# A change to a kernel

A Trainium2 kernel in raw Bass. Each change is traced through the code before it is run; then its result is given, and at the end why.

## The inputs

From the reference program:

~~~python
kernel_name = 'mk_xattn_ffn_d1_seqx_r4_c2f571'
~~~

The reference program's inputs, by name, type and shape:

~~~text
x: float32 [8, 512, 512]
ctx_2048: float32 [8, 64, 512]
itok_Sx4_0_63: int32 [512, 4]
L0_xattn_desc_router: float32 [64, 512]
L0_xattn_W_q: float32 [512, 512]
L0_xattn_b_q: float32 [512]
L0_ffn_Wg: float32 [8, 512]
L0_ffn_W1: float32 [1792, 512]
L0_ffn_W2: float32 [512, 1792]
L0_ffn_W3: float32 [1792, 512]
L0_ffn_A1: float32 [8, 32, 512]
L0_ffn_B1: float32 [8, 1792, 32]
L0_ffn_A2: float32 [8, 32, 1792]
L0_ffn_B2: float32 [8, 512, 32]
L0_ffn_A3: float32 [8, 32, 512]
L0_ffn_B3: float32 [8, 1792, 32]
~~~

## The kernel

This version passes the check below. Parts that the changes do not touch are left out, as marked.

~~~python
import concourse.bass as bass
from concourse import mybir
from contextlib import ExitStack
P = 128
B, S, H, F = 8, 512, 512, 1792
N, TOK = 64, 4
E, R = 8, 32
ER = E * R
KC = H // P
TT = S // P
FC = F // P
AC = ER // P
GROUPS = FC // 2
UPC = 2 * KC * P + 2 * AC * P
DNC = H + ER
WCOLS = UPC + DNC
LORA = 2 * KC * P
SELR = 32
EPS = 1e-5
FAR = 3.0e38
SCALE = float(H) ** -0.5
f32 = mybir.dt.float32
# ... lines 23 to 25 left out
ALU = mybir.AluOpType
ACT = mybir.ActivationFunctionType
def build_front(nc, io, scratch, keep):
    w_scr, x1_scr, xt_scr, sel_scr = scratch
    A13h, A13l, B2h, B2l = keep
    with ExitStack() as ctx:
        def sb(name, shape, dt=f32):
            return ctx.enter_context(nc.sbuf_tensor(name, shape, dt))
        def sem(name):
            return ctx.enter_context(nc.semaphore(name))
# ... lines 36 to 83 left out
        pt = [ctx.enter_context(nc.psum_tensor(f"pt{i}", [P, 512], f32)) for i in range(5)]
        pm = ctx.enter_context(nc.psum_tensor("pm", [P, 512], f32))
        pc = [ctx.enter_context(nc.psum_tensor(f"pc{i}", [P, 512], f32)) for i in range(2)]
# ... lines 87 to 105 left out
        xt_ready = sem("xt_ready")
# ... lines 107 to 119 left out
        NAT = [("W1", 0, H), ("W3", H, H), ("B1", 2 * H, ER), ("B3", 2 * H + ER, ER),
# ... lines 121 to 172 left out
        def _(pool):
            pool.memset(ident[:, :], 0.0).then_inc(consts, 1)
            pool.wait_ge(consts, 1)
            pool.affine_select(out=ident[:, :], in_=ident[:, :], compare_op=ALU.not_equal, fill=1.0,
                               base=0, pattern=[[-1, P]], channel_multiplier=1).then_inc(consts, 1)
            pool.memset(ones_row[:, :], 1.0).then_inc(consts, 1)
            pool.memset(sel[:, :, :], 0.0).then_inc(consts, 1)
            pool.iota(iota_set[:, :], pattern=[[1, N]], base=0, channel_multiplier=0,
                      allow_small_or_imprecise_dtypes=True).then_inc(consts, 1)
            pool.iota(iota_exp[:, :], pattern=[[1, E]], base=0, channel_multiplier=0,
                      allow_small_or_imprecise_dtypes=True).then_inc(consts, 1)
            xr = io["x"].rearrange("b (i p) h -> b p i h", p=P)
            pool.dma_start(x_in[:, :, :], xr[0, :, :, :]).then_inc(x_loaded, 16)
            pool.dma_start(ctx_in[:, :], io["ctx"][0, :, :]).then_inc(ctx_loaded, 16)
            for b in range(B):
                pool.wait_ge(x1_done, TT * (b + 1))
                if b + 1 < B:
                    pool.dma_start(x_in[:, :, :], xr[b + 1, :, :, :]).then_inc(x_loaded, 16)
                    pool.dma_start(ctx_in[:, :], io["ctx"][b + 1, :, :]).then_inc(ctx_loaded, 16)
                pool.dma_start(x1_scr[b, :, :, :], x1[:, :, :]).then_inc(x1_out, 16)
                pool.wait_ge(xt_done, 2 * TT * (b + 1))
                pool.dma_start(xt_scr[b, :, :, :], xt2[:, :, :]).then_inc(xt_out, 16)
                pool.wait_ge(wdt_done, 2 * (b + 1))
                pool.dma_start(sel_scr[b, :, :], sel_t[:, :]).then_inc(sel_out, 16)
            for s, n in ((x1_out, B), (xt_out, B), (sel_out, B), (ws_wrap, 1), (ws_out[0], GROUPS),
                         (ws_out[1], GROUPS)):
                pool.wait_ge(s, 16 * n)
# ... lines 200 to 319 left out
            def root(n):
                act.wait_ge(ve_done, n)
                act.activation(sd[:, :], ve[:, :], ACT.Sqrt).then_inc(sd_done, 1)
# ... lines 323 to 330 left out
            def expo(n, scale):
                act.wait_ge(gap_done, n)
                act.activation(eg[:, :], gap[:, :], ACT.Exp, scale=scale).then_inc(eg_done, 1)
# ... lines 334 to 347 left out
        def _(v):
# ... lines 349 to 423 left out
            for b in range(B):
# ... lines 425 to 433 left out
                link(ins)
                v.tensor_tensor(wd[:, :, :], oh[:, 0, :, :], oh[:, 1, :, :], ALU.add).then_inc(wd_done, 1)
                if b >= 1:
                    v.wait_ge(x1_out, 16 * b)
                for i in range(TT):
                    v.wait_ge(mix_ready, TT * b + i + 1)
                    v.tensor_tensor(x1[:, i, :], pc[i % 2][:, :], x_in[:, i, :], ALU.add).then_inc(x1_done, 1)
                v.wait_ge(x1_done, TT * (b + 1))
                norm(x1, 2 * b + 2)
# ... lines 443 to 449 left out
def build_ffn(nc, out, scratch, keep):
    w_scr, x1_scr, xt_scr, sel_scr = scratch
    A13h, A13l, B2h, B2l = keep
    with ExitStack() as ctx:
        def sb(name, shape, dt=f32):
            return ctx.enter_context(nc.sbuf_tensor(name, shape, dt))
        def sem(name):
            return ctx.enter_context(nc.semaphore(name))
        def pair(name, shape, dt=f32):
            return [sb(f"{name}{j}", shape, dt) for j in range(2)]
        up_raw, dn_raw = pair("up_raw", [P, UPC]), pair("dn_raw", [P, DNC])
        up_hi, up_lo = pair("up_hi", [P, UPC], f32r), pair("up_lo", [P, UPC], f32r)
        dn_hi, dn_lo = pair("dn_hi", [P, DNC], f32r), pair("dn_lo", [P, DNC], f32r)
        xt_raw = sb("xt_raw", [P, KC, S])
        xt_hi = sb("xt_hi", [P, KC, S], f32r)
        xt_lo = sb("xt_lo", [P, KC, S], f32r)
        am_hi = sb("am_hi", [P, 2, 2, AC, S], f32r)
        am_lo = sb("am_lo", [P, 2, 2, AC, S], f32r)
        mask = sb("mask", [P, 3, AC, S])
        rw = sb("rw", [P, 2, S])
        gate0, gate1 = pair("gate0_", [P, S]), pair("gate1_", [P, S])
        pq, sq = pair("pq", [P, S]), pair("sq", [P, S])
        p_hi, p_lo = pair("p_hi", [P, S], f32r), pair("p_lo", [P, S], f32r)
        s_hi, s_lo = pair("s_hi", [P, S], f32r), pair("s_lo", [P, S], f32r)
        credit = sb("credit", [P, 16])
        acc = sb("acc", [P, TT, H])
        g_acc = sb("g_acc", [P, 2, AC, S])
        x1p = [ctx.enter_context(nc.psum_tensor(f"x1p{j}", [P, S], f32)) for j in range(2)]
        x3p = [ctx.enter_context(nc.psum_tensor(f"x3p{j}", [P, S], f32)) for j in range(2)]
        dp = [ctx.enter_context(nc.psum_tensor(f"dp{i}", [P, 512], f32)) for i in range(4)]
        up_in = [sem(f"up_in{j}") for j in range(2)]
        dn_in = [sem(f"dn_in{j}") for j in range(2)]
        up_hi_done = [sem(f"up_hi_done{j}") for j in range(2)]
        dn_hi_done = [sem(f"dn_hi_done{j}") for j in range(2)]
        up_ready = [sem(f"up_ready{j}") for j in range(2)]
        dn_ready = [sem(f"dn_ready{j}") for j in range(2)]
        xt_in, xt_hi_done, xt_ready = sem("xt_in"), sem("xt_hi_done"), sem("xt_split")
        mask_in, acc_in = sem("mask_in"), sem("acc_in")
        dp_ready, dp_free = sem("dp_ready"), sem("dp_free")
        ah_done, al_done = sem("ah_done"), sem("al_done")
        am0, am1 = sem("am0"), sem("am1")
        x1a, x3a, x1b, x3b = sem("x1a"), sem("x3a"), sem("x1b"), sem("x3b")
        silu0, silu1 = sem("silu0"), sem("silu1")
        p_done, q_done, s_done = sem("p_done"), sem("q_done"), sem("s_done")
        ph, sh, pl, sl = sem("ph"), sem("sh"), sem("pl"), sem("sl")
        g_done, gh, gl = sem("g_done"), sem("gh"), sem("gl")
        g_zero, y_out = sem("g_zero"), sem("y_out")
        dve, dve_g = sem("dve2"), sem("dve_g")
        block = ctx.enter_context(nc.Block())
        DPB = 4 + 8 * GROUPS + 4
        MASK_DMAS = 3 * E + 2
        @block.sync
        def _(sp):
            def load(sem_free, need, dst, src, sem_in):
                need = sp.snap(need)
                sp.wait_ge(sem_free, need)
                sp.dma_start(dst, src).then_inc(sem_in, 16)
            sp.dma_start(up_raw[0][:, :], w_scr[0, :, 0:UPC]).then_inc(up_in[0], 16)
            with sp.Fori(0, B) as b:
                load(xt_ready, KC * b + 1, xt_raw[:, :, :], xt_scr[b, :, :, :], xt_in)
                need = sp.snap(AC * b + 1)
                sp.wait_ge(gl, need)
                for m in range(3):
                    for e in range(E):
                        a, r0 = e // (P // R), (e % (P // R)) * R
                        sp.dma_start(mask[r0:r0 + R, m, a, :], sel_scr[b, m * E + e, :].partition_broadcast(R))\
                          .then_inc(mask_in, 16)
                for s in range(2):
                    sp.dma_start(rw[:, s, :], sel_scr[b, 3 * E + s, :].partition_broadcast(P)).then_inc(mask_in, 16)
                load(y_out, 16 * b + 16, acc[:, :, :], x1_scr[b, :, :, :], acc_in)
                with sp.Fori(0, GROUPS) as g:
                    q1 = sp.snap(b * GROUPS + g + 1)
                    load(up_ready[1], q1, up_raw[1][:, :], w_scr[sp.snap(2 * g + 1), :, 0:UPC], up_in[1])
                    for j in range(2):
                        load(dn_ready[j], q1, dn_raw[j][:, :], w_scr[sp.snap(2 * g + j), :, UPC:WCOLS], dn_in[j])
                    load(up_ready[0], q1, up_raw[0][:, :], w_scr[sp.snap(2 * g + 2), :, 0:UPC], up_in[0])
        @block.gpsimd
        def _(pool):
            def up_split(j, n):
                pool.wait_ge(up_hi_done[j], n)
                pool.tensor_tensor(up_lo[j][:, :], up_raw[j][:, :], up_hi[j][:, :].bitcast(f32), ALU.subtract)\
                    .then_inc(up_ready[j], 1)
            def dn_split(j, n):
                pool.wait_ge(dn_hi_done[j], n)
                pool.tensor_tensor(dn_lo[j][:, :], dn_raw[j][:, :], dn_hi[j][:, :].bitcast(f32), ALU.subtract)\
                    .then_inc(dn_ready[j], 1)
            up_split(0, 1)
            with pool.Fori(0, B) as b:
                pool.wait_ge(gl, AC * b + 1)
                pool.wait_ge(mask_in, 16 * MASK_DMAS * (b + 1))
                for t in range(2 * AC):
                    m, a = t // AC, t % AC
                    pool.wait_ge(al_done, b * 2 * AC + (t + 1))
                    for dst, src in ((am_hi, gate0), (am_lo, gate1)):
                        ins = pool.tensor_tensor(dst[:, m, 1, a, :], src[t % 2][:, :], mask[:, 2, a, :], ALU.mult)
                    ins.then_inc(am1, 1)
                pool.memset(g_acc[:, :, :, :], 0.0).then_inc(g_zero, 1)
                with pool.Fori(0, GROUPS) as g:
                    q = b * GROUPS + g
                    up_split(1, q + 1)
                    up_split(0, q + 2)
                    dn_split(0, q + 1)
                    dn_split(1, q + 1)
        @block.scalar
        def _(act):
            def up_split(j, n):
                act.wait_ge(up_in[j], 16 * n)
                act.activation(up_hi[j][:, :], up_raw[j][:, :], ACT.Copy).then_inc(up_hi_done[j], 1)
            def dn_split(j, n):
                act.wait_ge(dn_in[j], 16 * n)
                act.activation(dn_hi[j][:, :], dn_raw[j][:, :], ACT.Copy).then_inc(dn_hi_done[j], 1)
            def group(b, g):
                q = b * GROUPS + g
                n = q * 2
                for j in range(2):
                    act.wait_ge(x1a, n + (j + 1))
                    act.activation(gate0[j][:, :], x1p[j][:, :], ACT.Silu).then_inc(silu0, 1)
                    if j == 0:
                        up_split(1, q + 1)
                    act.wait_ge(x1b, n + (j + 1))
                    act.activation(gate1[j][:, :], x1p[j][:, :], ACT.Silu).then_inc(silu1, 1)
                    if j == 0:
                        act.wait_ge(dp_ready, b * DPB + g * 8 + 4)
                    act.wait_ge(p_done, n + (j + 1))
                    act.activation(p_hi[j][:, :], pq[j][:, :], ACT.Copy).then_inc(ph, 1)
                    act.wait_ge(s_done, n + (j + 1))
                    act.activation(s_hi[j][:, :], sq[j][:, :], ACT.Copy).then_inc(sh, 1)
                    if j == 0:
                        up_split(0, q + 2)
                        dn_split(0, q + 1)
                        dn_split(1, q + 1)
            up_split(0, 1)
            with act.Fori(0, B) as b:
                act.wait_ge(xt_in, 16 * (b + 1))
                for k in range(KC):
                    act.activation(xt_hi[:, k, :], xt_raw[:, k, :], ACT.Copy).then_inc(xt_hi_done, 1)
                for t in range(2 * AC):
                    act.wait_ge(dp_ready, b * DPB + (t + 1))
                    if t >= 2:
                        act.wait_ge(am0, b * 2 * AC + (t - 1))
                        act.wait_ge(am1, b * 2 * AC + (t - 1))
                    act.activation(gate0[t % 2][:, :].bitcast(f32r), dp[t][:, :], ACT.Copy).then_inc(ah_done, 1)
                act.wait_ge(am1, 2 * AC * (b + 1))
                with act.Fori(0, GROUPS) as g:
                    group(b, g)
                for a in range(AC):
                    act.wait_ge(g_done, b * AC + (a + 1))
                    act.activation((p_hi, s_hi)[a][0][:, :], g_acc[:, 0, a, :], ACT.Copy).then_inc(gh, 1)
                act.wait_ge(dp_free, b * DPB + (DPB + 4))
                act.dma_start(out[b, :, :].rearrange("(i p) h -> p i h", p=P), acc[:, :, :]).then_inc(y_out, 16)
            act.wait_ge(y_out, 16 * B + 16)
        @block.vector
        def _(v):
            v.memset(credit[:, 0:1], 0.0).then_inc(dp_free, 4)
            v.memset(credit[:, 1:2], 0.0).then_inc(silu1, 2)
            v.memset(credit[:, 2:3], 0.0).then_inc(q_done, 2)
            v.memset(credit[:, 3:4], 0.0).then_inc(up_ready[1], 1)
            v.memset(credit[:, 4:5], 0.0).then_inc(dn_ready[0], 1)
            v.memset(credit[:, 5:6], 0.0).then_inc(dn_ready[1], 1)
            v.memset(credit[:, 6:7], 0.0).then_inc(gl, 1)
            v.memset(credit[:, 7:8], 0.0).then_inc(xt_ready, 1)
            v.memset(credit[:, 8:9], 0.0).then_inc(y_out, 16)
            def down_adds(b, g):
                v.wait_ge(g_zero, b + 1)
                v.wait_ge(acc_in, 16 * (b + 1))
                for t in range(8):
                    v.wait_ge(dp_ready, b * DPB + g * 8 + (4 + t + 1))
                    to = acc[:, t, :] if t < TT else g_acc[:, (t - TT) // AC, (t - TT) % AC, :]
                    v.tensor_tensor(to, dp[t % 4][:, :], to, ALU.add).then_inc(dp_free, 1)
            def group(b, g, down):
                n = b * FC + g * 2
                for j in range(2):
                    v.wait_ge(silu0, n + (j + 1))
                    v.tensor_tensor(gate0[j][:, :], gate0[j][:, :], rw[:, 0, :], ALU.mult).then_inc(dve, 1)
                    v.wait_ge(dve, n * 2 + (2 * j + 1))
                    v.wait_ge(x3a, n + (j + 1))
                    v.tensor_tensor(pq[j][:, :], x3p[j][:, :], gate0[j][:, :], ALU.mult).then_inc(p_done, 1)
                    if down and j == 0:
                        down_adds(b, g - 1)
                    v.wait_ge(silu1, n + (j + 3))
                    v.tensor_tensor(gate1[j][:, :], gate1[j][:, :], rw[:, 1, :], ALU.mult).then_inc(dve, 1)
                    v.wait_ge(dve, n * 2 + (2 * j + 2))
                    v.wait_ge(x3b, n + (j + 1))
                    v.tensor_tensor(sq[j][:, :], x3p[j][:, :], gate1[j][:, :], ALU.mult).then_inc(q_done, 1)
                    v.wait_ge(q_done, n + (j + 3))
                    v.tensor_tensor(sq[j][:, :], sq[j][:, :], pq[j][:, :], ALU.add).then_inc(s_done, 1)
                    v.wait_ge(ph, n + (j + 1))
                    v.tensor_tensor(p_lo[j][:, :], pq[j][:, :], p_hi[j][:, :].bitcast(f32), ALU.subtract)\
                     .then_inc(pl, 1)
                    v.wait_ge(sh, n + (j + 1))
                    v.tensor_tensor(s_lo[j][:, :], sq[j][:, :], s_hi[j][:, :].bitcast(f32), ALU.subtract)\
                     .then_inc(sl, 1)
            with v.Fori(0, B) as b:
                for k in range(KC):
                    v.wait_ge(xt_hi_done, b * KC + (k + 1))
                    v.tensor_tensor(xt_lo[:, k, :], xt_raw[:, k, :], xt_hi[:, k, :].bitcast(f32), ALU.subtract)\
                     .then_inc(xt_ready, 1)
                v.wait_ge(mask_in, 16 * MASK_DMAS * (b + 1))
                for t in range(2 * AC):
                    m, a = t // AC, t % AC
                    v.wait_ge(ah_done, b * 2 * AC + (t + 1))
                    v.tensor_tensor(gate1[t % 2][:, :].bitcast(f32r), dp[t][:, :], gate0[t % 2][:, :], ALU.subtract)\
                     .then_inc(dp_free, 1)
                    v.tensor_tensor(am_hi[:, m, 0, a, :], gate0[t % 2][:, :], mask[:, 0, a, :], ALU.mult)\
                     .then_inc(al_done, 1)
                    v.wait_ge(al_done, b * 2 * AC + (t + 1))
                    v.tensor_tensor(am_lo[:, m, 0, a, :], gate1[t % 2][:, :], mask[:, 0, a, :], ALU.mult)\
                     .then_inc(am0, 1)
                group(b, 0, False)
                with v.Fori(1, GROUPS) as g:
                    group(b, g, True)
                down_adds(b, GROUPS - 1)
                v.wait_ge(dp_free, b * DPB + (4 + 4 + 8 * GROUPS))
                for a in range(AC):
                    v.tensor_tensor(g_acc[:, 0, a, :], g_acc[:, 0, a, :], mask[:, 1, a, :], ALU.mult)
                    ins = v.tensor_tensor(g_acc[:, 1, a, :], g_acc[:, 1, a, :], mask[:, 2, a, :], ALU.mult)
                ins.then_inc(dve_g, 1)
                v.wait_ge(dve_g, b + 1)
                for a in range(AC):
                    v.tensor_tensor(g_acc[:, 0, a, :], g_acc[:, 0, a, :], g_acc[:, 1, a, :], ALU.subtract)\
                     .then_inc(g_done, 1)
                for a in range(AC):
                    v.wait_ge(gh, b * AC + (a + 1))
                    ins = v.tensor_tensor((p_lo, s_lo)[a][0][:, :], g_acc[:, 0, a, :],
                                          (p_hi, s_hi)[a][0][:, :].bitcast(f32), ALU.subtract).then_inc(gl, 1)
                for i in range(TT):
                    v.wait_ge(dp_ready, b * DPB + (DPB - TT + i + 1))
                    v.tensor_tensor(acc[:, i, :], dp[i][:, :], acc[:, i, :], ALU.add).then_inc(dp_free, 1)
        @block.tensor
        def _(pe):
            def product(dst, pairs, start, stop, group_open=False):
                for x, (lh, ll, rh, rl) in enumerate(pairs):
                    for y, (lhs, rhs) in enumerate(((lh, rh), (lh, rl), (ll, rh))):
                        mm = pe.matmul(dst, lhs, rhs, start=start and x == 0 and y == 0,
                                       stop=stop and x == len(pairs) - 1 and y == 2, skip_group_check=True)
                return mm
            def base(j, m):
                at = m * KC * P
                return [(up_hi[j][:, at + k * P:at + (k + 1) * P], up_lo[j][:, at + k * P:at + (k + 1) * P],
                         xt_hi[:, k, :], xt_lo[:, k, :]) for k in range(KC)]
            def lora(j, m, s):
                at = LORA + m * AC * P
                return [(up_hi[j][:, at + a * P:at + (a + 1) * P], up_lo[j][:, at + a * P:at + (a + 1) * P],
                         am_hi[:, m, s, a, :], am_lo[:, m, s, a, :]) for a in range(AC)]
            def down(b, g):
                q = b * GROUPS + g
                pe.wait_ge(sl, q * 2 + 2)
                for j in range(2):
                    pe.wait_ge(dn_ready[j], q + 2)
                for t in range(8):
                    pe.wait_ge(dp_free, b * DPB + g * 8 + (4 + t + 1))
                    pairs = []
                    for j in range(2):
                        if t < TT:
                            c = slice(t * P, (t + 1) * P)
                            pairs.append((s_hi[j][:, c], s_lo[j][:, c], dn_hi[j][:, 0:H], dn_lo[j][:, 0:H]))
                        else:
                            a = (t - TT) % AC
                            c = slice(H + a * P, H + (a + 1) * P)
                            hi, lo = (s_hi, s_lo) if t < TT + AC else (p_hi, p_lo)
                            pairs.append((dn_hi[j][:, c], dn_lo[j][:, c], hi[j][:, :], lo[j][:, :]))
                    mm = product(dp[t % 4][:, :], pairs, True, True)
                    mm.then_inc(dp_ready, 1)
            def group(b, g, with_down):
                q = b * GROUPS + g
                n = q * 2
                for j in range(2):
                    first = isinstance(g, int) and j == 0
                    pe.wait_ge(up_ready[j], q + (1 + j))
                    pe.wait_ge(silu1, n + (j + 1))
                    product(x1p[j][:, :], base(j, 0), True, False)
                    if first:
                        pe.wait_ge(am0, b * 2 * AC + AC)
                    product(x1p[j][:, :], lora(j, 0, 0), False, True).then_inc(x1a, 1)
                    pe.wait_ge(q_done, n + (j + 1))
                    product(x3p[j][:, :], base(j, 1), True, False)
                    if first:
                        pe.wait_ge(am0, b * 2 * AC + 2 * AC)
                    product(x3p[j][:, :], lora(j, 1, 0), False, True).then_inc(x3a, 1)
                    if with_down and j == 0:
                        down(b, g - 1)
                    pe.wait_ge(silu0, n + (j + 1))
                    if first:
                        pe.wait_ge(am1, b * 2 * AC + 2 * AC)
                    product(x1p[j][:, :], lora(j, 0, 1), False, True).then_inc(x1b, 1)
                    pe.wait_ge(p_done, n + (j + 1))
                    product(x3p[j][:, :], lora(j, 1, 1), False, True).then_inc(x3b, 1)
            with pe.Fori(0, B) as b:
                for t in range(2 * AC):
                    m, a = t // AC, t % AC
                    if t == 0:
                        pe.wait_ge(xt_ready, b * KC + (KC + 1))
                    pe.wait_ge(dp_free, b * DPB + (t + 1))
                    c = slice(a * P, (a + 1) * P)
                    product(dp[t][:, :], [(A13h[:, m, k, c], A13l[:, m, k, c], xt_hi[:, k, :], xt_lo[:, k, :])
                                          for k in range(KC)], True, True).then_inc(dp_ready, 1)
                group(b, 0, False)
                with pe.Fori(1, GROUPS) as g:
                    group(b, g, True)
                down(b, GROUPS - 1)
                pe.wait_ge(gl, AC * b + (AC + 1))
                for i in range(TT):
                    pe.wait_ge(dp_free, b * DPB + (DPB - TT + i + 1))
                    c = slice(i * P, (i + 1) * P)
                    product(dp[i][:, :], [(hi[0][:, c], lo[0][:, c], B2h[:, a, :], B2l[:, a, :])
                                          for a, (hi, lo) in enumerate(((p_hi, p_lo), (s_hi, s_lo)))],
                            True, True).then_inc(dp_ready, 1)
def build(nc, io, out):
    def dram(name, shape):
        return nc.dram_tensor(name, shape, f32, kind="Internal").ap()
    scratch = (dram("w_scr", (FC + 1, P, WCOLS)), dram("x1_scr", (B, P, TT, H)),
               dram("xt_scr", (B, P, KC, S)), dram("sel_scr", (B, SELR, S)))
    with (nc.sbuf_tensor("A13h", [P, 2, KC, ER], f32r) as A13h, nc.sbuf_tensor("A13l", [P, 2, KC, ER], f32r) as A13l,
          nc.sbuf_tensor("B2h", [P, AC, H], f32r) as B2h, nc.sbuf_tensor("B2l", [P, AC, H], f32r) as B2l):
        keep = (A13h, A13l, B2h, B2l)
        build_front(nc, io, scratch, keep)
        build_ffn(nc, out, scratch, keep)
_INS = {"x": "x", "ctx_2048": "ctx", "itok_Sx4_0_63": "tok", "L0_xattn_desc_router": "desc", "L0_xattn_W_q": "W_q",
# ... lines 768 to 770 left out
def kernel(**inputs):
# ... lines 772 to 777 left out
    for name, short in _INS.items():
        a = _np.ascontiguousarray(inputs[name])
        arrays[f"in_{name}"] = a
        io[short] = nc.dram_tensor(f"in_{name}", a.shape, _mybir.dt.from_np(a.dtype), kind="ExternalInput").ap()
    out = nc.dram_tensor("out_0", (B, S, H), _mybir.dt.float32, kind="ExternalOutput").ap()
# ... lines 783 to 786 left out
~~~

## The check

Each version is built for the chip and then run in the instruction-level simulator with its race detector on. The run must end, and the outputs must be finite and agree with the reference within bounds. A version can fail by a data race, a semaphore race, a deadlock, NaN or inf, wrong values, a read of memory that it has not written, or a refusal by the build. The simulator fills memory that was never written with NaN and refuses most reads of bytes that still belong to an earlier tile.

## Change 1, to the kernel above

~~~diff
--- before.py
+++ after.py
@@ -465,12 +465,14 @@
         xt_lo = sb("xt_lo", [P, KC, S], f32r)
         am_hi = sb("am_hi", [P, 2, 2, AC, S], f32r)
         am_lo = sb("am_lo", [P, 2, 2, AC, S], f32r)
-        mask = sb("mask", [P, 3, AC, S])
+        mask_a = sb("mask_a", [P, 2, AC, S])
+        mask_g = sb("mask_g", [P, 2, AC, S])
         rw = sb("rw", [P, 2, S])
         gate0, gate1 = pair("gate0_", [P, S]), pair("gate1_", [P, S])
         pq, sq = pair("pq", [P, S]), pair("sq", [P, S])
         p_hi, p_lo = pair("p_hi", [P, S], f32r), pair("p_lo", [P, S], f32r)
         s_hi, s_lo = pair("s_hi", [P, S], f32r), pair("s_lo", [P, S], f32r)
+        g_hi, g_lo = p_hi, p_lo
         credit = sb("credit", [P, 16])
         acc = sb("acc", [P, TT, H])
         g_acc = sb("g_acc", [P, 2, AC, S])
@@ -483,46 +485,80 @@
         dn_hi_done = [sem(f"dn_hi_done{j}") for j in range(2)]
         up_ready = [sem(f"up_ready{j}") for j in range(2)]
         dn_ready = [sem(f"dn_ready{j}") for j in range(2)]
-        xt_in, xt_hi_done, xt_ready = sem("xt_in"), sem("xt_hi_done"), sem("xt_split")
-        mask_in, acc_in = sem("mask_in"), sem("acc_in")
+        xt_in, xt_hi_done, xt_ready = sem("xt_in"), sem("xt_hi_done"), sem("xt_ready")
+        rw_in, mask_a_in, mask_g_in, acc_in = sem("rw_in"), sem("mask_a_in"), sem("mask_g_in"), sem("acc_in")
         dp_ready, dp_free = sem("dp_ready"), sem("dp_free")
         ah_done, al_done = sem("ah_done"), sem("al_done")
         am0, am1 = sem("am0"), sem("am1")
         x1a, x3a, x1b, x3b = sem("x1a"), sem("x3a"), sem("x1b"), sem("x3b")
         silu0, silu1 = sem("silu0"), sem("silu1")
         p_done, q_done, s_done = sem("p_done"), sem("q_done"), sem("s_done")
-        ph, sh, pl, sl = sem("ph"), sem("sh"), sem("pl"), sem("sl")
+        ph, sh, sl = sem("ph"), sem("sh"), sem("sl")
         g_done, gh, gl = sem("g_done"), sem("gh"), sem("gl")
         g_zero, y_out = sem("g_zero"), sem("y_out")
-        dve, dve_g = sem("dve2"), sem("dve_g")
+        gate, g_prod = sem("gate"), sem("g_prod")
         block = ctx.enter_context(nc.Block())
-        DPB = 4 + 8 * GROUPS + 4
-        MASK_DMAS = 3 * E + 2
+        DPB = 8 * GROUPS + 4
+        def dp_base(b, g, last=False):
+            late = isinstance(g, int) and g == GROUPS - 1 and not last
+            return b * DPB + g * 8 + (8 if late else 4)
+        def blocks(eng, body):
+            with eng.Fori(0, B - 1) as b:
+                body(b, False)
+            body(B - 1, True)
+        def pairs_of_chunks(eng, group, b, last):
+            group(b, 0, last)
+            with eng.Fori(1, GROUPS - 1) as g:
+                group(b, g, last)
+            group(b, GROUPS - 1, last)
         @block.sync
         def _(sp):
+            def val(x):
+                return x if isinstance(x, int) else sp.snap(x)
             def load(sem_free, need, dst, src, sem_in):
-                need = sp.snap(need)
+                need = val(need)
                 sp.wait_ge(sem_free, need)
                 sp.dma_start(dst, src).then_inc(sem_in, 16)
-            sp.dma_start(up_raw[0][:, :], w_scr[0, :, 0:UPC]).then_inc(up_in[0], 16)
-            with sp.Fori(0, B) as b:
-                load(xt_ready, KC * b + 1, xt_raw[:, :, :], xt_scr[b, :, :, :], xt_in)
-                need = sp.snap(AC * b + 1)
-                sp.wait_ge(gl, need)
-                for m in range(3):
+            def load_masks(dst, which, b, sem_in):
+                for s, m in enumerate(which):
                     for e in range(E):
                         a, r0 = e // (P // R), (e % (P // R)) * R
-                        sp.dma_start(mask[r0:r0 + R, m, a, :], sel_scr[b, m * E + e, :].partition_broadcast(R))\
-                          .then_inc(mask_in, 16)
+                        sp.dma_start(dst[r0:r0 + R, s, a, :], sel_scr[b, m * E + e, :].partition_broadcast(R))\
+                          .then_inc(sem_in, 16)
+            def load_rw(b):
                 for s in range(2):
-                    sp.dma_start(rw[:, s, :], sel_scr[b, 3 * E + s, :].partition_broadcast(P)).then_inc(mask_in, 16)
+                    sp.dma_start(rw[:, s, :], sel_scr[b, 3 * E + s, :].partition_broadcast(P)).then_inc(rw_in, 16)
+            def group(b, g):
+                q1 = val(b * GROUPS + g + 1)
+                load(up_ready[1], q1, up_raw[1][:, :], w_scr[val(2 * g + 1), :, 0:UPC], up_in[1])
+                for j in range(2):
+                    load(dn_ready[j], q1, dn_raw[j][:, :], w_scr[val(2 * g + j), :, UPC:WCOLS], dn_in[j])
+                load(up_ready[0], q1, up_raw[0][:, :], w_scr[val(2 * g + 2), :, 0:UPC], up_in[0])
+            def body(b, last):
+                group(b, 0)
+                need = val(AC * b + 1)
+                sp.wait_ge(gl, need)
+                load_masks(mask_g, (1, 2), b, mask_g_in)
                 load(y_out, 16 * b + 16, acc[:, :, :], x1_scr[b, :, :, :], acc_in)
-                with sp.Fori(0, GROUPS) as g:
-                    q1 = sp.snap(b * GROUPS + g + 1)
-                    load(up_ready[1], q1, up_raw[1][:, :], w_scr[sp.snap(2 * g + 1), :, 0:UPC], up_in[1])
-                    for j in range(2):
-                        load(dn_ready[j], q1, dn_raw[j][:, :], w_scr[sp.snap(2 * g + j), :, UPC:WCOLS], dn_in[j])
-                    load(up_ready[0], q1, up_raw[0][:, :], w_scr[sp.snap(2 * g + 2), :, 0:UPC], up_in[0])
+                if not last:
+                    load(xt_ready, KC * b + (KC + 1), xt_raw[:, :, :], xt_scr[val(b + 1), :, :, :], xt_in)
+                    need0, need1 = val(2 * AC * b + 2 * AC), val(2 * AC * b + (2 * AC + 1))
+                    nxt = val(b + 1)
+                    sp.wait_ge(am0, need0)
+                    sp.wait_ge(am1, need1)
+                    load_masks(mask_a, (0, 2), nxt, mask_a_in)
+                with sp.Fori(1, GROUPS) as g:
+                    group(b, g)
+                if not last:
+                    nxt = val(b + 1)
+                    need = val(FC * b + (FC + 2))
+                    sp.wait_ge(q_done, need)
+                    load_rw(nxt)
+            sp.dma_start(xt_raw[:, :, :], xt_scr[0, :, :, :]).then_inc(xt_in, 16)
+            sp.dma_start(up_raw[0][:, :], w_scr[0, :, 0:UPC]).then_inc(up_in[0], 16)
+            load_masks(mask_a, (0, 2), 0, mask_a_in)
+            load_rw(0)
+            blocks(sp, body)
         @block.gpsimd
         def _(pool):
             def up_split(j, n):
@@ -533,23 +569,26 @@
                 pool.wait_ge(dn_hi_done[j], n)
                 pool.tensor_tensor(dn_lo[j][:, :], dn_raw[j][:, :], dn_hi[j][:, :].bitcast(f32), ALU.subtract)\
                     .then_inc(dn_ready[j], 1)
-            up_split(0, 1)
-            with pool.Fori(0, B) as b:
-                pool.wait_ge(gl, AC * b + 1)
-                pool.wait_ge(mask_in, 16 * MASK_DMAS * (b + 1))
+            def masked(b):
+                pool.wait_ge(mask_a_in, 32 * E * (b + 1))
                 for t in range(2 * AC):
                     m, a = t // AC, t % AC
                     pool.wait_ge(al_done, b * 2 * AC + (t + 1))
                     for dst, src in ((am_hi, gate0), (am_lo, gate1)):
-                        ins = pool.tensor_tensor(dst[:, m, 1, a, :], src[t % 2][:, :], mask[:, 2, a, :], ALU.mult)
+                        ins = pool.tensor_tensor(dst[:, m, 1, a, :], src[t % 2][:, :], mask_a[:, 1, a, :], ALU.mult)
                     ins.then_inc(am1, 1)
-                pool.memset(g_acc[:, :, :, :], 0.0).then_inc(g_zero, 1)
+            def body(b, last):
                 with pool.Fori(0, GROUPS) as g:
                     q = b * GROUPS + g
                     up_split(1, q + 1)
                     up_split(0, q + 2)
                     dn_split(0, q + 1)
                     dn_split(1, q + 1)
+                if not last:
+                    masked(b + 1)
+            up_split(0, 1)
+            masked(0)
+            blocks(pool, body)
         @block.scalar
         def _(act):
             def up_split(j, n):
@@ -558,14 +597,29 @@
             def dn_split(j, n):
                 act.wait_ge(dn_in[j], 16 * n)
                 act.activation(dn_hi[j][:, :], dn_raw[j][:, :], ACT.Copy).then_inc(dn_hi_done[j], 1)
-            def group(b, g):
+            def xt_split(b):
+                act.wait_ge(xt_in, 16 * (b + 1))
+                for k in range(KC):
+                    act.activation(xt_hi[:, k, :], xt_raw[:, k, :], ACT.Copy).then_inc(xt_hi_done, 1)
+            def a_split(b, at):
+                for t in range(2 * AC):
+                    act.wait_ge(dp_ready, at + (t + 1))
+                    if t >= 2:
+                        act.wait_ge(am0, b * 2 * AC + (t - 1))
+                        act.wait_ge(am1, b * 2 * AC + t)
+                    act.activation(gate0[t % 2][:, :].bitcast(f32r), dp[t][:, :], ACT.Copy).then_inc(ah_done, 1)
+            def group(b, g, last):
                 q = b * GROUPS + g
                 n = q * 2
+                final = isinstance(g, int) and g == GROUPS - 1
                 for j in range(2):
                     act.wait_ge(x1a, n + (j + 1))
                     act.activation(gate0[j][:, :], x1p[j][:, :], ACT.Silu).then_inc(silu0, 1)
                     if j == 0:
                         up_split(1, q + 1)
+                    elif final and not last:
+                        act.wait_ge(x3a, n + 2)
+                        xt_split(b + 1)
                     act.wait_ge(x1b, n + (j + 1))
                     act.activation(gate1[j][:, :], x1p[j][:, :], ACT.Silu).then_inc(silu1, 1)
                     if j == 0:
@@ -578,110 +632,118 @@
                         up_split(0, q + 2)
                         dn_split(0, q + 1)
                         dn_split(1, q + 1)
-            up_split(0, 1)
-            with act.Fori(0, B) as b:
-                act.wait_ge(xt_in, 16 * (b + 1))
-                for k in range(KC):
-                    act.activation(xt_hi[:, k, :], xt_raw[:, k, :], ACT.Copy).then_inc(xt_hi_done, 1)
-                for t in range(2 * AC):
-                    act.wait_ge(dp_ready, b * DPB + (t + 1))
-                    if t >= 2:
-                        act.wait_ge(am0, b * 2 * AC + (t - 1))
-                        act.wait_ge(am1, b * 2 * AC + (t - 1))
-                    act.activation(gate0[t % 2][:, :].bitcast(f32r), dp[t][:, :], ACT.Copy).then_inc(ah_done, 1)
-                act.wait_ge(am1, 2 * AC * (b + 1))
-                with act.Fori(0, GROUPS) as g:
-                    group(b, g)
+            def body(b, last):
+                act.wait_ge(am1, 2 * AC * b + (2 * AC + 1))
+                pairs_of_chunks(act, group, b, last)
+                if not last:
+                    a_split(b + 1, b * DPB + (DPB - 8))
                 for a in range(AC):
                     act.wait_ge(g_done, b * AC + (a + 1))
-                    act.activation((p_hi, s_hi)[a][0][:, :], g_acc[:, 0, a, :], ACT.Copy).then_inc(gh, 1)
-                act.wait_ge(dp_free, b * DPB + (DPB + 4))
+                    act.activation(g_hi[a][:, :], g_acc[:, 0, a, :], ACT.Copy).then_inc(gh, 1)
+                act.wait_ge(dp_free, dp_base(b, GROUPS - 1, last) + 12)
                 act.dma_start(out[b, :, :].rearrange("(i p) h -> p i h", p=P), acc[:, :, :]).then_inc(y_out, 16)
+            up_split(0, 1)
+            xt_split(0)
+            a_split(0, 0)
+            blocks(act, body)
             act.wait_ge(y_out, 16 * B + 16)
         @block.vector
         def _(v):
-            v.memset(credit[:, 0:1], 0.0).then_inc(dp_free, 4)
-            v.memset(credit[:, 1:2], 0.0).then_inc(silu1, 2)
-            v.memset(credit[:, 2:3], 0.0).then_inc(q_done, 2)
-            v.memset(credit[:, 3:4], 0.0).then_inc(up_ready[1], 1)
-            v.memset(credit[:, 4:5], 0.0).then_inc(dn_ready[0], 1)
-            v.memset(credit[:, 5:6], 0.0).then_inc(dn_ready[1], 1)
-            v.memset(credit[:, 6:7], 0.0).then_inc(gl, 1)
-            v.memset(credit[:, 7:8], 0.0).then_inc(xt_ready, 1)
-            v.memset(credit[:, 8:9], 0.0).then_inc(y_out, 16)
-            def down_adds(b, g):
-                v.wait_ge(g_zero, b + 1)
-                v.wait_ge(acc_in, 16 * (b + 1))
-                for t in range(8):
-                    v.wait_ge(dp_ready, b * DPB + g * 8 + (4 + t + 1))
-                    to = acc[:, t, :] if t < TT else g_acc[:, (t - TT) // AC, (t - TT) % AC, :]
-                    v.tensor_tensor(to, dp[t % 4][:, :], to, ALU.add).then_inc(dp_free, 1)
-            def group(b, g, down):
+            for x, (s, n) in enumerate(((dp_free, 4), (silu1, 2), (q_done, 2), (up_ready[1], 1), (dn_ready[0], 1),
+                                        (dn_ready[1], 1), (gl, 1), (xt_ready, 1), (am1, 1), (y_out, 16))):
+                v.memset(credit[:, x:x + 1], 0.0).then_inc(s, n)
+            def zero_g():
+                v.memset(g_acc[:, :, :, :], 0.0).then_inc(g_zero, 1)
+            def xt_split(b):
+                for k in range(KC):
+                    v.wait_ge(xt_hi_done, b * KC + (k + 1))
+                    v.tensor_tensor(xt_lo[:, k, :], xt_raw[:, k, :], xt_hi[:, k, :].bitcast(f32), ALU.subtract)\
+                     .then_inc(xt_ready, 1)
+            def masked(b):
+                v.wait_ge(mask_a_in, 32 * E * (b + 1))
+                for t in range(2 * AC):
+                    m, a = t // AC, t % AC
+                    v.wait_ge(ah_done, b * 2 * AC + (t + 1))
+                    v.tensor_tensor(gate1[t % 2][:, :].bitcast(f32r), dp[t][:, :], gate0[t % 2][:, :], ALU.subtract)\
+                     .then_inc(dp_free, 1)
+                    v.tensor_tensor(am_hi[:, m, 0, a, :], gate0[t % 2][:, :], mask_a[:, 0, a, :], ALU.mult)\
+                     .then_inc(al_done, 1)
+                    v.wait_ge(al_done, b * 2 * AC + (t + 1))
+                    v.tensor_tensor(am_lo[:, m, 0, a, :], gate1[t % 2][:, :], mask_a[:, 0, a, :], ALU.mult)\
+                     .then_inc(am0, 1)
+            def g_adds(at):
+                for t in range(2 * AC):
+                    v.wait_ge(dp_ready, at + (t + 1))
+                    to = g_acc[:, t // AC, t % AC, :]
+                    v.tensor_tensor(to, dp[t][:, :], to, ALU.add).then_inc(dp_free, 1)
+            def out_adds(at):
+                for i in range(TT):
+                    v.wait_ge(dp_ready, at + (2 * AC + i + 1))
+                    v.tensor_tensor(acc[:, i, :], dp[i][:, :], acc[:, i, :], ALU.add).then_inc(dp_free, 1)
+            def group(b, g, last):
                 n = b * FC + g * 2
+                final = isinstance(g, int) and g == GROUPS - 1
                 for j in range(2):
                     v.wait_ge(silu0, n + (j + 1))
-                    v.tensor_tensor(gate0[j][:, :], gate0[j][:, :], rw[:, 0, :], ALU.mult).then_inc(dve, 1)
-                    v.wait_ge(dve, n * 2 + (2 * j + 1))
+                    v.tensor_tensor(gate0[j][:, :], gate0[j][:, :], rw[:, 0, :], ALU.mult).then_inc(gate, 1)
+                    v.wait_ge(gate, n * 2 + (2 * j + 1))
                     v.wait_ge(x3a, n + (j + 1))
                     v.tensor_tensor(pq[j][:, :], x3p[j][:, :], gate0[j][:, :], ALU.mult).then_inc(p_done, 1)
-                    if down and j == 0:
-                        down_adds(b, g - 1)
+                    if j == 0 and not (isinstance(g, int) and g == 0):
+                        v.wait_ge(g_zero, b + 1)
+                        v.wait_ge(acc_in, 16 * (b + 1))
+                        g_adds(b * DPB + g * 8 - 4)
+                        out_adds(b * DPB + g * 8 - 4)
+                    if j == 1 and final and not last:
+                        xt_split(b + 1)
                     v.wait_ge(silu1, n + (j + 3))
-                    v.tensor_tensor(gate1[j][:, :], gate1[j][:, :], rw[:, 1, :], ALU.mult).then_inc(dve, 1)
-                    v.wait_ge(dve, n * 2 + (2 * j + 2))
+                    v.tensor_tensor(gate1[j][:, :], gate1[j][:, :], rw[:, 1, :], ALU.mult).then_inc(gate, 1)
+                    v.wait_ge(gate, n * 2 + (2 * j + 2))
                     v.wait_ge(x3b, n + (j + 1))
                     v.tensor_tensor(sq[j][:, :], x3p[j][:, :], gate1[j][:, :], ALU.mult).then_inc(q_done, 1)
                     v.wait_ge(q_done, n + (j + 3))
                     v.tensor_tensor(sq[j][:, :], sq[j][:, :], pq[j][:, :], ALU.add).then_inc(s_done, 1)
                     v.wait_ge(ph, n + (j + 1))
-                    v.tensor_tensor(p_lo[j][:, :], pq[j][:, :], p_hi[j][:, :].bitcast(f32), ALU.subtract)\
-                     .then_inc(pl, 1)
+                    v.tensor_tensor(p_lo[j][:, :], pq[j][:, :], p_hi[j][:, :].bitcast(f32), ALU.subtract)
                     v.wait_ge(sh, n + (j + 1))
                     v.tensor_tensor(s_lo[j][:, :], sq[j][:, :], s_hi[j][:, :].bitcast(f32), ALU.subtract)\
                      .then_inc(sl, 1)
-            with v.Fori(0, B) as b:
-                for k in range(KC):
-                    v.wait_ge(xt_hi_done, b * KC + (k + 1))
-                    v.tensor_tensor(xt_lo[:, k, :], xt_raw[:, k, :], xt_hi[:, k, :].bitcast(f32), ALU.subtract)\
-                     .then_inc(xt_ready, 1)
-                v.wait_ge(mask_in, 16 * MASK_DMAS * (b + 1))
-                for t in range(2 * AC):
-                    m, a = t // AC, t % AC
-                    v.wait_ge(ah_done, b * 2 * AC + (t + 1))
-                    v.tensor_tensor(gate1[t % 2][:, :].bitcast(f32r), dp[t][:, :], gate0[t % 2][:, :], ALU.subtract)\
-                     .then_inc(dp_free, 1)
-                    v.tensor_tensor(am_hi[:, m, 0, a, :], gate0[t % 2][:, :], mask[:, 0, a, :], ALU.mult)\
-                     .then_inc(al_done, 1)
-                    v.wait_ge(al_done, b * 2 * AC + (t + 1))
-                    v.tensor_tensor(am_lo[:, m, 0, a, :], gate1[t % 2][:, :], mask[:, 0, a, :], ALU.mult)\
-                     .then_inc(am0, 1)
-                group(b, 0, False)
-                with v.Fori(1, GROUPS) as g:
-                    group(b, g, True)
-                down_adds(b, GROUPS - 1)
-                v.wait_ge(dp_free, b * DPB + (4 + 4 + 8 * GROUPS))
+            def body(b, last):
+                v.wait_ge(rw_in, 32 * (b + 1))
+                pairs_of_chunks(v, group, b, last)
+                if not last:
+                    masked(b + 1)
+                at = dp_base(b, GROUPS - 1, last)
+                g_adds(at)
+                v.wait_ge(mask_g_in, 32 * E * (b + 1))
+                v.wait_ge(dp_free, at + 8)
                 for a in range(AC):
-                    v.tensor_tensor(g_acc[:, 0, a, :], g_acc[:, 0, a, :], mask[:, 1, a, :], ALU.mult)
-                    ins = v.tensor_tensor(g_acc[:, 1, a, :], g_acc[:, 1, a, :], mask[:, 2, a, :], ALU.mult)
-                ins.then_inc(dve_g, 1)
-                v.wait_ge(dve_g, b + 1)
+                    v.tensor_tensor(g_acc[:, 0, a, :], g_acc[:, 0, a, :], mask_g[:, 0, a, :], ALU.mult)
+                    v.tensor_tensor(g_acc[:, 1, a, :], g_acc[:, 1, a, :], mask_g[:, 1, a, :], ALU.mult)\
+                     .then_inc(g_prod, 1)
                 for a in range(AC):
+                    v.wait_ge(g_prod, b * AC + (a + 1))
                     v.tensor_tensor(g_acc[:, 0, a, :], g_acc[:, 0, a, :], g_acc[:, 1, a, :], ALU.subtract)\
                      .then_inc(g_done, 1)
                 for a in range(AC):
                     v.wait_ge(gh, b * AC + (a + 1))
-                    ins = v.tensor_tensor((p_lo, s_lo)[a][0][:, :], g_acc[:, 0, a, :],
-                                          (p_hi, s_hi)[a][0][:, :].bitcast(f32), ALU.subtract).then_inc(gl, 1)
-                for i in range(TT):
-                    v.wait_ge(dp_ready, b * DPB + (DPB - TT + i + 1))
-                    v.tensor_tensor(acc[:, i, :], dp[i][:, :], acc[:, i, :], ALU.add).then_inc(dp_free, 1)
+                    v.tensor_tensor(g_lo[a][:, :], g_acc[:, 0, a, :], g_hi[a][:, :].bitcast(f32), ALU.subtract)\
+                     .then_inc(gl, 1)
+                out_adds(at)
+                if not last:
+                    v.wait_ge(gl, AC * b + (AC + 1))
+                    zero_g()
+            zero_g()
+            xt_split(0)
+            masked(0)
+            blocks(v, body)
         @block.tensor
         def _(pe):
-            def product(dst, pairs, start, stop, group_open=False):
-                for x, (lh, ll, rh, rl) in enumerate(pairs):
+            def product(dst, operands, start, stop):
+                for x, (lh, ll, rh, rl) in enumerate(operands):
                     for y, (lhs, rhs) in enumerate(((lh, rh), (lh, rl), (ll, rh))):
                         mm = pe.matmul(dst, lhs, rhs, start=start and x == 0 and y == 0,
-                                       stop=stop and x == len(pairs) - 1 and y == 2, skip_group_check=True)
+                                       stop=stop and x == len(operands) - 1 and y == 2, skip_group_check=True)
                 return mm
             def base(j, m):
                 at = m * KC * P
@@ -691,69 +753,68 @@
                 at = LORA + m * AC * P
                 return [(up_hi[j][:, at + a * P:at + (a + 1) * P], up_lo[j][:, at + a * P:at + (a + 1) * P],
                          am_hi[:, m, s, a, :], am_lo[:, m, s, a, :]) for a in range(AC)]
-            def down(b, g):
+            def a_tiles(b, at):
+                for t in range(2 * AC):
+                    m, a = t // AC, t % AC
+                    pe.wait_ge(dp_free, at + (t + 1))
+                    c = slice(a * P, (a + 1) * P)
+                    for k in range(KC):
+                        if t == 0:
+                            pe.wait_ge(xt_ready, b * KC + (k + 2))
+                        mm = product(dp[t][:, :], [(A13h[:, m, k, c], A13l[:, m, k, c], xt_hi[:, k, :],
+                                                    xt_lo[:, k, :])], k == 0, k == KC - 1)
+                    mm.then_inc(dp_ready, 1)
+            def down(b, g, at, finish=False):
                 q = b * GROUPS + g
-                pe.wait_ge(sl, q * 2 + 2)
                 for j in range(2):
                     pe.wait_ge(dn_ready[j], q + 2)
-                for t in range(8):
-                    pe.wait_ge(dp_free, b * DPB + g * 8 + (4 + t + 1))
-                    pairs = []
-                    for j in range(2):
-                        if t < TT:
-                            c = slice(t * P, (t + 1) * P)
-                            pairs.append((s_hi[j][:, c], s_lo[j][:, c], dn_hi[j][:, 0:H], dn_lo[j][:, 0:H]))
-                        else:
-                            a = (t - TT) % AC
-                            c = slice(H + a * P, H + (a + 1) * P)
-                            hi, lo = (s_hi, s_lo) if t < TT + AC else (p_hi, p_lo)
-                            pairs.append((dn_hi[j][:, c], dn_lo[j][:, c], hi[j][:, :], lo[j][:, :]))
-                    mm = product(dp[t % 4][:, :], pairs, True, True)
-                    mm.then_inc(dp_ready, 1)
-            def group(b, g, with_down):
+                pe.wait_ge(sl, q * 2 + 2)
+                for t in range(2 * AC):
+                    pe.wait_ge(dp_free, at + (t + 1))
+                    c = slice(H + (t % AC) * P, H + (t % AC + 1) * P)
+                    hi, lo = (s_hi, s_lo) if t < AC else (p_hi, p_lo)
+                    product(dp[t][:, :], [(dn_hi[j][:, c], dn_lo[j][:, c], hi[j][:, :], lo[j][:, :])
+                                          for j in range(2)], True, True).then_inc(dp_ready, 1)
+                for i in range(TT):
+                    pe.wait_ge(dp_free, at + (2 * AC + i + 1))
+                    c = slice(i * P, (i + 1) * P)
+                    mm = product(dp[i][:, :], [(s_hi[j][:, c], s_lo[j][:, c], dn_hi[j][:, 0:H], dn_lo[j][:, 0:H])
+                                               for j in range(2)], True, not finish)
+                    if not finish:
+                        mm.then_inc(dp_ready, 1)
+                if finish:
+                    pe.wait_ge(gl, AC * b + (AC + 1))
+                    for i in range(TT):
+                        c = slice(i * P, (i + 1) * P)
+                        product(dp[i][:, :], [(g_hi[a][:, c], g_lo[a][:, c], B2h[:, a, :], B2l[:, a, :])
+                                              for a in range(AC)], False, True).then_inc(dp_ready, 1)
+            def group(b, g, last):
                 q = b * GROUPS + g
                 n = q * 2
+                opening = isinstance(g, int) and g == 0
                 for j in range(2):
-                    first = isinstance(g, int) and j == 0
                     pe.wait_ge(up_ready[j], q + (1 + j))
                     pe.wait_ge(silu1, n + (j + 1))
-                    product(x1p[j][:, :], base(j, 0), True, False)
-                    if first:
-                        pe.wait_ge(am0, b * 2 * AC + AC)
-                    product(x1p[j][:, :], lora(j, 0, 0), False, True).then_inc(x1a, 1)
+                    if opening and j == 0:
+                        pe.wait_ge(am0, b * 2 * AC + 2 * AC)
+                    product(x1p[j][:, :], base(j, 0) + lora(j, 0, 0), True, True).then_inc(x1a, 1)
                     pe.wait_ge(q_done, n + (j + 1))
-                    product(x3p[j][:, :], base(j, 1), True, False)
-                    if first:
-                        pe.wait_ge(am0, b * 2 * AC + 2 * AC)
-                    product(x3p[j][:, :], lora(j, 1, 0), False, True).then_inc(x3a, 1)
-                    if with_down and j == 0:
-                        down(b, g - 1)
+                    product(x3p[j][:, :], base(j, 1) + lora(j, 1, 0), True, True).then_inc(x3a, 1)
+                    if j == 0 and not opening:
+                        down(b, g - 1, b * DPB + g * 8 - 4)
                     pe.wait_ge(silu0, n + (j + 1))
-                    if first:
-                        pe.wait_ge(am1, b * 2 * AC + 2 * AC)
+                    if opening and j == 0:
+                        pe.wait_ge(am1, b * 2 * AC + (2 * AC + 1))
                     product(x1p[j][:, :], lora(j, 0, 1), False, True).then_inc(x1b, 1)
                     pe.wait_ge(p_done, n + (j + 1))
                     product(x3p[j][:, :], lora(j, 1, 1), False, True).then_inc(x3b, 1)
-            with pe.Fori(0, B) as b:
-                for t in range(2 * AC):
-                    m, a = t // AC, t % AC
-                    if t == 0:
-                        pe.wait_ge(xt_ready, b * KC + (KC + 1))
-                    pe.wait_ge(dp_free, b * DPB + (t + 1))
-                    c = slice(a * P, (a + 1) * P)
-                    product(dp[t][:, :], [(A13h[:, m, k, c], A13l[:, m, k, c], xt_hi[:, k, :], xt_lo[:, k, :])
-                                          for k in range(KC)], True, True).then_inc(dp_ready, 1)
-                group(b, 0, False)
-                with pe.Fori(1, GROUPS) as g:
-                    group(b, g, True)
-                down(b, GROUPS - 1)
-                pe.wait_ge(gl, AC * b + (AC + 1))
-                for i in range(TT):
-                    pe.wait_ge(dp_free, b * DPB + (DPB - TT + i + 1))
-                    c = slice(i * P, (i + 1) * P)
-                    product(dp[i][:, :], [(hi[0][:, c], lo[0][:, c], B2h[:, a, :], B2l[:, a, :])
-                                          for a, (hi, lo) in enumerate(((p_hi, p_lo), (s_hi, s_lo)))],
-                            True, True).then_inc(dp_ready, 1)
+            def body(b, last):
+                pairs_of_chunks(pe, group, b, last)
+                if not last:
+                    a_tiles(b + 1, b * DPB + (DPB - 8))
+                down(b, GROUPS - 1, dp_base(b, GROUPS - 1, last), finish=True)
+            a_tiles(0, 0)
+            blocks(pe, body)
 def build(nc, io, out):
     def dram(name, shape):
         return nc.dram_tensor(name, shape, f32, kind="Internal").ap()
~~~

### Trace

1. Hunks in order.
   - Buffers: `mask` [P,3,AC,S] becomes `mask_a` and `mask_g`, each [P,2,AC,S]. `g_hi, g_lo = p_hi, p_lo` are aliases.
   - Semaphores: `mask_in` splits into `rw_in`, `mask_a_in`, `mask_g_in`. `pl`, `dve`, `dve_g` go; `gate`, `g_prod` come; the string "xt_split" becomes "xt_ready". `DPB` loses 4.
   - sync: the next block's xt, masks and rw are prefetched.
   - gpsimd: `masked` moves to the block end; the g_acc memset leaves.
   - scalar: `xt_split` goes into the last group, `a_split` after it.
   - vector: credits loop with `am1` added, `zero_g`, `g_adds`, `out_adds`.
   - tensor: `a_tiles` for b+1 before the last `down`, whose output tiles stay open for the B2 product.

2. Space, in bytes per partition, with UPC=1536, DNC=768.
   - Kept A13/B2 24576; up 36864; dn 18432; xt 24576; am 32768: 137216.
   - Masks 16384, rw 4096, gates 8192, pq/sq 8192, p/s splits 16384, credit 64, acc and g_acc 16384: 69696.
   - The total is 206912. The Trainium skill gives about 208 KiB, so about 5,900 remain.
   - PSUM stays at 2+2+4 = 8 banks.

3. Do the dp tile numbers still agree? GROUPS=7, DPB=60.
   - Block 0: `a_tiles(0,0)` takes 0..3. `down(g-1)` at `g*8 - 4` takes 4..11 for g=1 and 44..51 for g=6.
   - `a_tiles(1, 52)` takes 52..55. `dp_base` with late gives 56, so 56..63. Block 1's first down is at 64. These join exactly.
   - In block 7 nothing is prefetched: `dp_base` gives 420+52=472..479, after 44..51 of that block.
   - The finish issues 4 g tiles and 4 output increments, 8 in all; the first half of each output tile increments nothing (`if not finish`).

4. Can TensorE overwrite a bank still being read?
   - The credit is 4, so `dp_free >= at+t+1` means at+t-3 tiles were freed, the previous user of bank t.
   - For output tile i, `at + (2*AC+i+1)` requires g tile i to be added. The B2 half goes to the same open bank with start False, and VectorE reads only after `dp_ready` at+5+i.
   - Each of the four open groups has its own bank, so no `first_mm` clears another's bits, by the Trainium skill's PSUM page.

5. Does `g_hi` = `p_hi` destroy live operands?
   - Tiles t=2,3 of the last down read `p_hi[0]` and `p_hi[1]`. ScalarE writes `g_hi[a]` after `g_done`, which follows `g_adds` having waited `dp_ready` at+4, so both reads are over.
   - The output half reads only `s_hi/s_lo`, which the aliases no longer touch.
   - In the next block, ScalarE waits `dp_ready >= b*DPB + 4` (64 for b=1) before `p_hi[0]`. That equals the end of tile 63, so the B2 products have finished. VectorE's `p_lo` follows `ph`. This stays ordered.

6. xt prefetch: is `xt_raw` or `xt_hi` replaced early?
   - sync waits `xt_ready >= KC*b + 5`, the credit plus four `xt_lo` splits of block b, each after `xt_hi_done`.
   - ScalarE rewrites `xt_hi` in the last group only after `x3a, n + 2`, the last base product. VectorE writes `xt_lo` after `xt_hi_done`.
   - `a_tiles` waits `b*KC + (k+2)`: 2, 3, 4, 5 for b=0.

7. The am1 counts with a credit: for t=2, `am1 >= b*4 + 2` means one pool tile done, so `gate0[0]` is free; `am0 >= 1` covers VectorE. At t=3, 3 and 2. Pool's first increment follows `al_done`, which VectorE raises after the credit memset, so the two incrementers are ordered. PE and ScalarE wait 4b+5, the full block.

8. Are am tiles and gates replaced while used?
   - VectorE's `masked(b+1)` comes after its `x3b` wait n+2, the last lora read. Pool's writes follow `al_done`.
   - ScalarE's t=0,1 writes to gate0 come after the group's `p_done` waits. VectorE's gate1 write at t>=2 follows `ah_done`, which followed ScalarE's `am1` wait for t-2.
   - The next Silu into gate0 follows `am1 >= 4b+5`, and the Silu into gate1 follows `x1b`, behind PE's `am0` wait.

9. Masks and rw.
   - Two masks times E=8 DMAs times 16 is 256 = 32*E.
   - `mask_a` reloads after `am0` 4b+4 and `am1` 4b+5. `mask_g` reloads after `gl >= AC*b+1`, all previous products done.
   - `mask_g` holds rows 1 and 2, matching the old factors; `mask_a` holds 0 and 2.
   - `rw` reloads after `q_done >= 14b+16`, all sq products of the block plus the credit 2. VectorE waits `rw_in` 32(b+1).

10. g_acc on VectorE.
   - The memset moves to VectorE. `zero_g` after block b waits `gl >= 2b+3`; each `gl` follows `gh`, so ScalarE's reads are done.
   - Group 1 waits `g_zero >= b+1`. Consecutive adds to one tile are ordered through `dp_ready`, whose producer waited `dp_free`.
   - The products wait `dp_free at+8`, all g adds finished. The subtraction waits `g_prod` a+1, covering both products of a by the one in-order VectorE queue.
   - The dropped `pl` had no waiter; `sl` follows `p_lo` on that queue.

11. Deadlock over a block boundary?
   - sync issues `group(b,0)` before waiting on `gl` and `y_out` of block b-1. `dn_ready` 7b+1 and `up_ready[0]` 7b+1 come from block b-1's last group.
   - xt for b+1 is loaded before groups 1..6, so ScalarE's in-group split is fed.
   - ScalarE blocks on `x3a n+2`, which needs only `q_done n+2`, the previous group. PE's `x1b` needs `silu0`, already raised.
   - Then `a_tiles` needs xt splits and freed tiles 48..51, done at the last group's j=0. Pool leaves its loop and meets `mask_a_in`, already requested. No cycle appears.
   - acc: `y_out` 16b+16 follows ScalarE's wait dp_base+12, that is at+8 tiles freed.

12. Builder points. The front also has `sem("xt_ready")`, in a scope already left before build_ffn; the Trainium skill does not say whether a name may return. The extra `snap` values on sync raise register use by about ten; no printed line shows a limit. Tensor indices take ints or snapped values. Every pool operand is in SBUF.

13. Forecast: no unordered access or starved wait was found. The riskiest new access is `xt_hi` being rewritten inside the last group, closed by `act.wait_ge(x3a, n + 2)`. The residue is the reused semaphore name and sync's registers, either of which would be a refusal. A pass is expected.

Verdict before the run: it passes the check (chance of passing: 82 in 100).

### Result

The version passed the check.

## Why change 1 passed

A near version failed with a data race:

~~~text
RaceCondition: Single-core race (core 0)
WRITE(mask_a) without proper synchronization with prior op READ(mask_a) which is DVE instruction #691, but this WRITE is only synchronized with DVE instructions through #690. The current op is SDMA packets on HWDGE queue of SP (qSPDynamicHW) engines 0,1,2,3,4,5,6,7,8,9,10,11,12,13,14,15 (#156 on engine 0).
Prior Instruction I-3867 : DVE TensorTensor wait:S[al_done]>=4 out=[dt.float32r@am_lo_set+2560:[[4096, 128], [1, 512]]] in=[dt.float32@gate1_1_set:[[512, 128], [1, 512]], dt.float32@mask_a_set+512:[[2048, 128], [1, 512]]] op=AluOpType.mult  update:S[am0]++1
[cut]
~~~

From that version to this one:

~~~diff
--- before.py
+++ after.py
@@ -543,7 +543,8 @@
                 if not last:
                     load(xt_ready, KC * b + (KC + 1), xt_raw[:, :, :], xt_scr[val(b + 1), :, :, :], xt_in)
-                    need = val(2 * AC * b + (2 * AC + 1))
+                    need0, need1 = val(2 * AC * b + 2 * AC), val(2 * AC * b + (2 * AC + 1))
                     nxt = val(b + 1)
-                    sp.wait_ge(am1, need)
+                    sp.wait_ge(am0, need0)
+                    sp.wait_ge(am1, need1)
                     load_masks(mask_a, (0, 2), nxt, mask_a_in)
                 with sp.Fori(1, GROUPS) as g:
~~~

The near version breaks at the early reload of `mask_a`. In the kernel before the change, `sp.wait_ge(gl, need)` held back every mask load until the previous block's end. Now sync reloads `mask_a` for b+1 while block b is running, and two engines read it. Pool's last read raises `am1`. VectorE's last read writes `am_lo` and raises `am0`.

Pool starts tile t on `al_done`, which VectorE raises on its `am_hi` product, before its `am_lo` product. So `am1` orders VectorE only as far as `am_hi`. That is the near version's message: the write is ordered through DVE #690, and the read in I-3867 (#691) is left out. I-3867 waits `al_done`>=4 and writes `am_lo`+2560, which is m=1, a=1, the fourth tile of block 0. It updates `am0`, which sync did not wait for in that version.

The line `sp.wait_ge(am0, need0)`, with 4b+4, closes it, because `am0` has no credit and gains four per block. `am1` has a credit of one, hence 4b+5. The rule, from the code and the message: a buffer with two reading engines needs waits that cover each engine's last read, and one reader's semaphore covers, of the other reader, only what the first reader's waits cover, directly or through other engines. No chip run is shown.

The trace in hindsight. The forecast was right. Step 9 decided it: "`mask_a` reloads after `am0` 4b+4 and `am1` 4b+5". Recounted, 4b+4 is four VectorE products per block and 4b+5 adds the credit. It gave no reason why `am1` alone falls short, and the last step called the `xt_hi` rewrite riskiest. One clause is false: step 11 says that `x3a n+2` "needs only `q_done n+2`", but TensorE's queue must also pass `up_ready[1]` at q+2, `silu1` at n+2 and the j=0 half with its `down` first. ScalarE's part in those is issued before it blocks, so the finding of no cycle stands. The total 206912, tiles 52..55, 56..63 and 472..479, and the credit sums all recount. The result settles step 12's doubts: the repeated name "xt_ready" and the extra snapped values were accepted by the build. "About ten" registers was a guess. No step rested on left-out lines.

To carry over. When a load is moved ahead so that it overwrites a buffer two engines read, check that the loader's waits cover the last read of each. A semaphore from one reader, started by the other's earlier instruction, does not cover the other's later read.
